# A change to a kernel

A Trainium2 kernel in Tile for eight cores. Each change is traced through the code before it is run; then its result is given, and at the end why.

## The inputs

From the reference program:

~~~python
kernel_name = 'mk_macaron_d1_jaxref_r8_3186ab'
~~~

The reference program's inputs, by name, type and shape, before any split over the cores:

~~~text
L0_attn_x: bfloat16 [8, 256, 256]
L0_attn_Wu: bfloat16 [256, 256]
L0_attn_bu: bfloat16 [256]
L0_attn_Wv: bfloat16 [256, 256]
L0_attn_bv: bfloat16 [256]
L0_attn_Wg1: bfloat16 [64, 256]
L0_attn_bg1: bfloat16 [64]
L0_attn_Wg2: bfloat16 [256, 64]
L0_attn_bg2: bfloat16 [256]
L0_attn_conv_w: bfloat16 [256, 1, 3]
L0_attn_conv_b: bfloat16 [256]
L0_ffn_gate_w: bfloat16 [64, 256]
L0_ffn_e_bias: bfloat16 [64]
L0_ffn_w1: bfloat16 [64, 128, 256]
L0_ffn_w2: bfloat16 [64, 256, 128]
L0_ffn_shared_up_w: bfloat16 [512, 256]
L0_ffn_shared_down_w: bfloat16 [256, 512]
~~~

## The kernel

This version passes the check below.

~~~python
import contextlib
import numpy as np
from concourse import mybir, bass
from concourse.replica_groups import PhysicalAddress, get_dma_mask_from_physical, logical_to_physical_core_id
F32 = mybir.dt.float32
F16 = mybir.dt.float16
BF = mybir.dt.bfloat16
ALU = mybir.AluOpType
ACT = mybir.ActivationFunctionType
AX = mybir.AxisListType
GROUPS = [list(range(8))]
BIG = 1024.0
def input_shard_spec():
    ax = ("core_a", "core_b", "hbm")
    return {
        "L0_attn_x": (ax, None, None),
        "L0_ffn_w1": (ax, None, None),
        "L0_ffn_w2": (ax, None, None),
    }
def _consts():
    p = np.arange(128)
    k, e = p // 8, p % 8
    same = e[:, None] == e[None, :]
    lte = (same & (k[:, None] > k[None, :])).astype(np.float32)
    j, h, sl = np.meshgrid(np.arange(4), np.arange(2), np.arange(64), indexing="ij")
    es = (j + 4 * h).reshape(-1)
    iote = np.where(e[:, None] == es[None, :], sl.reshape(-1)[None, :], -1.0)
    row0 = (np.arange(16) % 2) * 1024 + (np.arange(16) // 2) * 128
    dkcol = np.diff(row0, prepend=0)[k].astype(np.float32)[:, None]
    c16 = np.concatenate([lte, iote, dkcol], axis=1).astype(np.float16)
    dm = np.zeros((128, 4, 8), np.float32)
    for jj in range(4):
        dm[p, jj, jj + 4 * (p // 64)] = 1.0
    sp = (p % 64).astype(np.float32)[:, None]
    c32 = np.concatenate([dm.reshape(128, 32), sp, 255.0 - sp, np.zeros((128, 2), np.float32)], axis=1).astype(np.float32)
    lt = np.zeros((8, 8, 2), np.float32)
    lt[:, :, 0] = -1.0 * (np.arange(8)[None, :] < np.arange(8)[:, None])
    lt[:, 0, 1] = 255.0 - BIG
    lt = lt.reshape(8, 16)
    return c16, c32, lt
def kernel(tc, ins, outs):
    nc = tc.nc
    ET = mybir.EngineType
    consts = [nc.inline_tensor(c, name=f"cst{i}") for i, c in enumerate(_consts())]
    with tc.sbuf_pool(name="sb", bufs=1) as sb, tc.psum_pool(name="pmm", bufs=6) as pmm, \
            tc.psum_pool(name="py", bufs=1) as pyp, \
            tc.manual_schedule(engines={ET.PE, ET.DVE, ET.Activation, ET.Pool, ET.SP}):
        _body(tc, nc, ins, outs, sb, pmm, pyp, consts)
def _body(tc, nc, ins, outs, sb, pmm, pyp, consts):
    out = outs[0]
    c16_d, c32_d, lt_d = consts
    MM = nc.tensor.matmul
    TR = nc.tensor.transpose
    V = nc.vector
    A = nc.scalar
    P = nc.gpsimd
    def T(name, shape, dt, tag=None):
        return sb.tile(shape, dt, name=name, tag=tag or name)
    def PS(name, shape=(128, 512), dt=F32):
        return pmm.tile(list(shape), dt, name=name, tag="mm")
    zero = T("zero", [128, 1], F32)
    P.memset(zero[:], 0.0)
    mhalf = T("mhalf", [128, 1], F32)
    P.memset(mhalf[:], -0.5)
    Mp = [T(f"Mp{L}", [128, 136], F16) for L in range(2)]
    opened = {}
    cb = T("cb", [128, 128], BF)
    P.memset(cb[:], 1.0)
    P.affine_select(out=cb[:], in_=cb[:], compare_op=ALU.is_equal, fill=0.0, base=0, pattern=[[-1, 128]], channel_multiplier=1)
    def open_ffn(L):
        tab = nc.dram_tensor(f"tab{L}", [2048, 264], F16)
        cnt_all = T(f"ca{L}", [64, 8, 2], F32)
        yd_all = [T(f"ya{L}_{j}", [128, 8, 256], F16) for j in range(4)]
        shared = [tab[:], Mp[L][:, 8:136], cnt_all[:]] + [y[:] for y in yd_all]
        stack = contextlib.ExitStack()
        cc = stack.enter_context(tc.collective(replica_groups=GROUPS, shared_outs=shared, sems=9))
        opened[L] = stack, cc, tab, cnt_all, yd_all
    open_ffn(0)
    for L in range(2):
        P.memset(Mp[L][:, 0:8], 0.0)
    x_sb = T("x_sb", [128, 2, 256], BF)
    nc.sync.dma_start(out=x_sb[:], in_=ins["L0_attn_x"][0].rearrange("(a p) d -> p a d", p=128))
    gw = T("gw", [64, 256], BF)
    nc.sync.dma_start(out=gw[:], in_=ins["L0_ffn_gate_w"].rearrange("(r e) d -> e r d", e=8))
    ebb = T("ebb", [128, 64], BF)
    nc.sync.dma_start(out=ebb[:], in_=ins["L0_ffn_e_bias"][None, :].to_broadcast([128, 64]))
    A.preload_act_table(ACT.Sigmoid)
    w1s = T("w1s", [128, 8, 256], BF)
    nc.sync.dma_start(out=w1s[:], in_=ins["L0_ffn_w1"].rearrange("e i d -> i e d"))
    sus = T("sus", [128, 4, 256], BF)
    nc.sync.dma_start(out=sus[:], in_=ins["L0_ffn_shared_up_w"].rearrange("(c p) d -> p c d", p=128))
    c16 = T("c16", [128, 641], F16)
    nc.sync.dma_start(out=c16[:], in_=c16_d[:])
    c32 = T("c32", [128, 36], F32)
    nc.sync.dma_start(out=c32[:], in_=c32_d[:])
    pid = nc.sync.partition_id()
    ltm = T("ltm", [64, 16], F32)
    nc.sync.dma_start(out=ltm[:], in_=lt_d[bass.ds(pid, 1), :].to_broadcast([64, 16]))
    w2s = T("w2s", [128, 8, 256], BF)
    sds = T("sds", [128, 2, 512], BF)
    wus = T("wus", [128, 2, 256], BF)
    wvs = T("wvs", [128, 2, 256], BF)
    wg1s = T("wg1s", [64, 256], BF)
    wg2s = T("wg2s", [128, 2, 64], BF)
    smb = T("smb", [128, 16], BF)
    P.memset(smb[:], 0.0)
    cbr = T("cbr", [1, 256], BF)
    idb = cb[:]
    dmask = c32[:, 0:32]
    sp = c32[:, 32:33]
    spq = c32[:, 33:34]
    lte = c16[:, 0:128]
    iote = c16[:, 128:640]
    dkcol = c16[:, 640:641]
    def load_w2():
        V.memset(w2s[0:1, 0, 0:1], 0.0)
        nc.sync.dma_start(out=w2s[:], in_=w2v[:])
    def small_loads():
        P.memset(smb[:, 0:2], 0.0)
        nc.sync.dma_start(out=smb[:, 0:2], in_=ins["L0_attn_bu"].rearrange("(c p) -> p c", p=128))
        nc.sync.dma_start(out=smb[:, 2:4], in_=ins["L0_attn_bv"].rearrange("(c p) -> p c", p=128))
        nc.sync.dma_start(out=smb[:, 4:6], in_=ins["L0_attn_bg2"].rearrange("(c p) -> p c", p=128))
        nc.sync.dma_start(out=smb[0:64, 6:7], in_=ins["L0_attn_bg1"][:, None])
        nc.sync.dma_start(out=smb[:, 8:14].rearrange("p (c j) -> p c j", c=2), in_=ins["L0_attn_conv_w"].rearrange("(c p) o j -> p c (o j)", p=128))
        nc.sync.dma_start(out=cbr[:], in_=ins["L0_attn_conv_b"][None, :])
    def load_sd():
        P.memset(sds[0:1, 0, 0:1], 0.0)
        nc.sync.dma_start(out=sds[:], in_=ins["L0_ffn_shared_down_w"].rearrange("(c p) s -> p c s", p=128))
    def load_attn():
        nc.sync.dma_start(out=wus[:], in_=ins["L0_attn_Wu"].rearrange("(c p) d -> p c d", p=128))
        nc.sync.dma_start(out=wvs[:], in_=ins["L0_attn_Wv"].rearrange("(c p) d -> p c d", p=128))
        nc.sync.dma_start(out=wg1s[:], in_=ins["L0_attn_Wg1"][:])
        nc.sync.dma_start(out=wg2s[:], in_=ins["L0_attn_Wg2"].rearrange("(c p) h -> p c h", p=128))
    w2v = ins["L0_ffn_w2"].rearrange("e (p c) i -> p e (c i)", c=2)
    onesb = T("onesb", [128, 128], BF)
    P.memset(onesb[:], 1.0)
    id16 = T("id16", [128, 128], F16)
    id32 = T("id32", [128, 128], F32)
    triones = T("triones", [128, 256], F16)
    tri = triones[:, 0:128]
    ones16 = triones[:, 128:256]
    trix = T("trix", [128, 128], F16)
    gct = [T(f"gct{L}", [128, 129], F16) for L in range(2)]
    P.memset(ones16, 1.0)
    P.tensor_copy(id16[:], idb)
    trii_t = T("trii", [128, 128], F16)
    trii = trii_t[:]
    P.affine_select(out=trii, in_=ones16, compare_op=ALU.is_ge, fill=0.0, base=0, pattern=[[1, 128]], channel_multiplier=-1)
    cntt = [T(f"cnt{L}", [64, 2], F32) for L in range(2)]
    for L in range(2):
        P.memset(cntt[L][:, 1:2], 1.0)
    def build_consts():
        P.tensor_tensor(trix[:], ones16, trii, op=ALU.subtract)
        P.tensor_scalar(tri, id16[:], scalar1=-(BIG + 1.0), scalar2=None, op0=ALU.mult)
        P.tensor_tensor(tri, tri, trii, op=ALU.add)
        for L in range(2):
            P.tensor_copy(gct[L][:, 128:129], dkcol)
        P.tensor_copy(id32[:], idb)
    ones32 = T("ones32", [128, 256], F32)
    xp = T("xp", [128, 2, 258], F16)
    eb = T("eb", [128, 64], F32)
    sm = T("sm", [128, 16], F32)
    gcT = T("gcT", [128, 2, 64], F32)
    w1T = T("w1T", [128, 2, 8, 128], BF)
    w2T = T("w2T", [128, 8, 256], BF)
    suT = T("suT", [128, 2, 512], BF)
    sdT = T("sdT", [128, 4, 256], BF)
    wg1T = T("wg1T", [128, 2, 64], BF)
    wg2T = T("wg2T", [64, 256], BF)
    diag = T("diag", [128, 2, 3, 128], BF)
    def wtr(blocks):
        ps = PS("pw", (128, 1024), BF)
        off = 0
        for b in blocks:
            n = b.shape[0]
            m = b.shape[1]
            TR(ps[0:m, off:off + n], b, idb[0:n, 0:n])
            off += n
        return ps[0:m, 0:off]
    def su_w():
        A.copy(suT[:].rearrange("p a b -> p (a b)"), wtr([sus[:, c, dk * 128:(dk + 1) * 128] for dk in range(2) for c in range(4)]))
    def w1_w():
        for dk in range(2):
            A.copy(w1T[:, dk].rearrange("p a b -> p (a b)"), wtr([w1s[:, e, dk * 128:(dk + 1) * 128] for e in range(8)]))
    def w2_w(h, cp):
        ps = wtr([w2s[:, e, c * 128:(c + 1) * 128] for e in range(h * 4, h * 4 + 4) for c in range(2)])
        cp(w2T[:, h * 4:(h + 1) * 4, :].rearrange("p a b -> p (a b)"), ps)
    def sd_w(h):
        V.tensor_copy(sdT[:, 2 * h:2 * h + 2].rearrange("p a b -> p (a b)"), wtr([sds[:, dc, c * 128:(c + 1) * 128] for c in (2 * h, 2 * h + 1) for dc in range(2)]))
    wuv = T("wuv", [128, 2, 2, 256], BF)
    wuT, wvT = wuv[:, 0], wuv[:, 1]
    def attn_tr1(k):
        w = (wus, wvs)[k]
        ps = PS("pw", (128, 1024), BF)
        for dk in range(2):
            for rc in range(2):
                o = (dk * 2 + rc) * 128
                TR(ps[:, o:o + 128], w[:, rc, dk * 128:(dk + 1) * 128], idb)
        return ps
    def attn_tr2(ps):
        for dk in range(2):
            TR(ps[:, 512 + dk * 64:512 + (dk + 1) * 64], wg1s[:, dk * 128:(dk + 1) * 128], idb[0:64, 0:64])
        for rc in range(2):
            TR(ps[0:64, 640 + rc * 128:768 + rc * 128], wg2s[:, rc, :], idb)
    def attn_ev(p1, p2):
        V.tensor_copy(wuv[:, 0].rearrange("p a b -> p (a b)"), p1[:, 0:512])
        V.tensor_copy(wuv[:, 1].rearrange("p a b -> p (a b)"), p2[:, 0:512])
        V.tensor_copy(wg1T[:].rearrange("p a b -> p (a b)"), p2[:, 512:640])
        V.tensor_copy(wg2T[:], p2[0:64, 640:896])
    def attn_consts():
        P.tensor_copy(sm[:], smb[:])
        for c in range(2):
            for j in range(3):
                A.activation(diag[:, c, j, :], idb, ACT.Copy, scale=sm[:, 8 + c * 3 + j:9 + c * 3 + j])
    gc = T("gc", [64, 256], F32)
    gsum = T("gsum", [64, 1], F32)
    gmean = T("gmean", [64, 1], F32)
    def gate_dve(k):
        if k == 0:
            V.reduce_sum(gsum[:], gw[:], axis=AX.X)
        else:
            V.tensor_scalar(gmean[:], gsum[:], scalar1=1.0 / 256, scalar2=None, op0=ALU.mult)
            V.tensor_scalar(gc[:], gw[:], scalar1=gmean[:, 0:1], scalar2=None, op0=ALU.subtract)
    def gate_pe():
        pgc = PS("pgc")
        for dk in range(2):
            TR(pgc[:, dk * 64:(dk + 1) * 64], gc[:, dk * 128:(dk + 1) * 128], id32[0:64, 0:64])
        A.copy(gcT[:].rearrange("p a b -> p (a b)"), pgc[:, 0:128])
    def ln(L, src, a, end=True):
        s6 = T(f"st{L}{a}", [128, 6], F32)
        mv = T(f"mv{L}{a}", [128, 2], F32)
        ve = T(f"ve{L}{a}", [128, 1], F32)
        rstd = T(f"rstd{L}{a}", [128, 1], F32)
        def aggr():
            V.bn_aggr(mv[:], s6[:])
        def eps():
            V.tensor_scalar(ve[:], mv[:, 1:2], scalar1=1e-5, scalar2=None, op0=ALU.add)
            P.tensor_tensor(rstd[:], ve[:], mhalf[:], op=ALU.pow)
        V.bn_stats(s6[:], src)
        if end:
            aggr()
            eps()
        return mv, rstd, aggr, eps
    def ln_apply(dst, src, mr):
        V.tensor_scalar(dst, src, scalar1=mr[0][:, 0:1], scalar2=mr[1][:, 0:1], op0=ALU.subtract, op1=ALU.mult)
    def dummy(tile, n, w=128):
        for _ in range(n):
            MM(tile[:, 0:w], onesb[:], suT[:, 0, 0:w], start=True, stop=True)
    py = [pyp.tile([128, 256], F32, name=f"py{a}", tag=f"y{a}") for a in range(2)]
    def front0():
        xh = T("xh0", [128, 2, 256], F16)
        s = T("s0", [128, 2, 64], F32)
        src = [x_sb[:, a, :] for a in range(2)]
        pT = [PS("pT", (128, 2, 128), BF) for a in range(2)]
        pgT = PS("pgT", (128, 2, 64), BF)
        gTb = T("gTb", [128, 2, 64], BF)
        xT = [T(f"xTb{a}", [128, 2, 128], BF) for a in range(2)]
        for dk in range(2):
            TR(pT[0][:, dk, :], x_sb[:, 0, dk * 128:(dk + 1) * 128], idb)
        A.copy(xT[0][:], pT[0][:])
        for dk in range(2):
            TR(pgT[:, dk, :], gw[:, dk * 128:(dk + 1) * 128], idb[0:64, 0:64])
        A.copy(gTb[:], pgT[:])
        for dk in range(2):
            TR(pT[1][:, dk, :], x_sb[:, 1, dk * 128:(dk + 1) * 128], idb)
        A.copy(xT[1][:], pT[1][:])
        pgs = PS("pgs")
        for dk in range(2):
            MM(pgs[:, 0:64], onesb[:], gTb[:, dk, :], start=(dk == 0), stop=(dk == 1))
        gsn = T("gsn", [128, 64], F32)
        A.mul(gsn[:], pgs[:, 0:64], -1.0)
        mr = [ln(0, src[a], a) for a in range(2)]
        V.tensor_copy(eb[:].rearrange("p (e r) -> p e r", e=8), ebb[:].rearrange("p (r e) -> p e r", e=8))
        pl = [PS("pl") for a in range(2)]
        lg = T("lg", [128, 2, 64], F32)
        for a in range(2):
            for dk in range(2):
                MM(pl[a][:, 0:64], xT[a][:, dk, :], gTb[:, dk, :], start=(dk == 0), stop=(dk == 1))
            V.scalar_tensor_tensor(lg[:, a, :], gsn[:], mr[a][0][:, 0:1], pl[a][:, 0:64], op0=ALU.mult, op1=ALU.add)
            A.activation(s[:, a, :], lg[:, a, :], ACT.Sigmoid, scale=mr[a][1][:, 0:1])
        for a in range(2):
            MM(py[a][:], idb, x_sb[:, a, :], start=True, stop=True)
        for a in range(2):
            if a == 0:
                ln_apply(xh[:, a, :], src[a], mr[a])
            else:
                nm = T("nmF", [128, 1], F32)
                V.tensor_scalar(nm[:], mr[a][0][:, 0:1], scalar1=mr[a][1][:, 0:1], scalar2=-1.0, op0=ALU.mult, op1=ALU.mult)
                A.activation(xh[:, a, :], src[a], ACT.Identity, bias=nm[:, 0:1], scale=mr[a][1][:, 0:1])
        w1_w()
        rt = router(0, s)
        f = rt["f"]
        f("sc", 0)
        send_xh(0, xh, 0)
        f("sc", 1, P)
        send_xh(0, xh, 1)
        build_consts()
        f("m8", 0, 0, 8)
        f("m8", 1, 0, 8)
        for n in ("gs", "t8", "gn", "scm"):
            for a in range(2):
                f(n, a)
        for a in range(2):
            f("k8", a)
        load_w2()
        for a in range(2):
            f("mp", a)
        return rt, xh
    def xh_T(xh, xhT, a):
        pxh = PS("pxh", (128, 2, 128), F16)
        for dk in range(2):
            TR(pxh[:, dk, :], xh[:, a, dk * 128:(dk + 1) * 128], id16[:])
        A.copy(xhT[:, :, a * 128:(a + 1) * 128], pxh[:])
    def send_xh(L, xh, a):
        stack, cc, tab, cnt_all, yd_all = opened[L]
        tv = tab[:].rearrange("(a r p) f -> r a p f", r=8, a=2)
        sem = cc.sems[8 * a]
        inc = cc.remote_dma_broadcast_einops(tv[:, a, :, 0:256], xh[:, a, :], remote_sem=sem, repeat="R p f -> S R p f")
        cc.wait_inc(sem, inc, acquire=[tab[a * 1024:(a + 1) * 1024, 0:256]])
    def router(L, s):
        sc = T(f"sc{L}", [128, 2, 64], F32)
        m8 = T(f"m8{L}", [128, 2, 8, 8], F32)
        gs = T(f"gs{L}", [128, 2, 8], F32)
        t8 = T(f"t8{L}", [128, 2, 8], F32)
        gneg = T(f"gn{L}", [128, 2, 8], F32)
        scm = T(f"scm{L}", [128, 2, 64], F32)
        k8 = T(f"k8{L}", [128, 2, 8], F32)
        mpA = T(f"ma{L}", [128, 2, 8, 8], F16)
        mpay = T(f"mp{L}", [128, 2, 64], F16)
        gpay = T(f"gp{L}", [128, 2, 8, 8], F16)
        def f_sc(a, eng=V):
            eng.tensor_tensor(sc[:, a], s[:, a], eb[:], op=ALU.add)
        def f_m8(a, g0, g1):
            for g in range(g0, g1):
                V.max(m8[:, a, g, :], sc[:, a].rearrange("p (e r) -> p r e", e=8)[:, g])
        def f_gs(a):
            V.tensor_tensor(gs[:, a], m8[:, a, :, 0], m8[:, a, :, 1], op=ALU.add)
        def f_t8(a):
            V.max(t8[:, a, :], gs[:, a])
        def f_gn(a):
            V.tensor_scalar(gneg[:, a], gs[:, a], scalar1=t8[:, a, 3:4], scalar2=-1e30, op0=ALU.is_lt, op1=ALU.mult)
        def f_scm(a):
            V.tensor_tensor(scm[:, a].rearrange("p (e g) -> p e g", e=8), sc[:, a].rearrange("p (e g) -> p e g", e=8), gneg[:, a, None, :].to_broadcast([128, 8, 8]), op=ALU.add)
        def f_k8(a):
            V.max(k8[:, a, :], scm[:, a, :])
        def f_mp(a):
            V.tensor_scalar(mpA[:, a].rearrange("p r e -> p e r"), scm[:, a].rearrange("p (e r) -> p e r", e=8), scalar1=k8[:, a, 5:6], scalar2=None, op0=ALU.is_ge)
        def f_mq(a):
            V.tensor_scalar(mpay[:, a, :], scm[:, a, :], scalar1=k8[:, a, 5:6], scalar2=None, op0=ALU.is_ge)
        loc = locals()
        return dict(f=lambda n, *a: loc["f_" + n](*a), s=s, scm=scm, k8=k8, mpA=mpA, mpay=mpay, gpay=gpay)
    def back(L, rt, xh):
        s, scm, k8, mpA, mpay, gpay, f = (rt[k] for k in ("s", "scm", "k8", "mpA", "mpay", "gpay", "f"))
        stack, cc, tab, cnt_all, yd_all = opened[L]
        Mall = Mp[L][:, 8:136].rearrange("p (r f) -> p r f", r=8)
        if True:
            tv = tab[:].rearrange("(a r p) f -> r a p f", r=8, a=2)
            inc = cc.remote_dma_broadcast_einops(Mall.rearrange("p r (a e) -> p r a e", a=2), mpA[:], remote_sem=cc.sems[1], rearrange="R p a S e -> S p R a e")
            cc.wait_inc(cc.sems[1], inc, acquire=[Mp[L][:, 8:136]])
            f("mq", 0)
            f("mq", 1)
            xhT = T(f"xhT{L}", [128, 2, 256], F16)
            if L == 0:
                for a in range(2):
                    xh_T(xh, xhT, a)
            else:
                xhT = rt["xhT"]
            hs = T(f"hs{L}", [128, 4, 256], F16)
            def shared_up(c2):
                psu = PS("psu", (128, 2, 256))
                for cc_ in range(2):
                    c = c2 * 2 + cc_
                    for dk in range(2):
                        MM(psu[:, cc_, :], suT[:, dk, c * 128:(c + 1) * 128], xhT[:, dk, :], start=(dk == 0), stop=(dk == 1))
                return psu
            def shared_act(c2, psu):
                rs = T(f"rs{L}_{c2}", [128, 2, 256], F32, f"rs{c2}")
                A.activation(rs[:], psu[:], ACT.Relu, scale=0.5 ** 0.5)
                A.activation(hs[:, c2 * 2:c2 * 2 + 2, :], rs[:], ACT.Square)
            def shared_down():
                for c in range(4):
                    for a in range(2):
                        yield MM(py[a][:], hs[:, c, a * 128:(a + 1) * 128], sdT[:, c, :], start=False, stop=False, skip_group_check=True)
            sd_iter = shared_down()
            def sd(n):
                for _ in range(n):
                    next(sd_iter)
            psu = []
            if L == 0:
                su_w()
            else:
                psu = [shared_up(0)]
            Mf = Mp[L][:, 8:136]
            Ms = Mp[L][:, 0:128]
            pc = PS("pc")
            for a in range(2):
                MM(pc[0:64, 0:2], mpay[:, a, :], ones16[:, 0:2], start=(a == 0), stop=(a == 1))
            cnt = cntt[L]
            A.copy(cnt[:, 0:1], pc[0:64, 0:1])
            inc = cc.remote_dma_broadcast_einops(cnt_all[:], cnt[:], remote_sem=cc.sems[3], repeat="R p f -> S p R f")
            cc.wait_inc(cc.sems[3], inc, acquire=[cnt_all[:]])
            vv = T(f"vv{L}", [128, 2, 64], F32)
            ws = T(f"ws{L}", [128, 2], F32)
            for a in range(2):
                V.scalar_tensor_tensor(vv[:, a, :], scm[:, a, :], k8[:, a, 5:6], s[:, a, :], op0=ALU.is_ge, op1=ALU.mult, accum_out=ws[:, a:a + 1])
            wt = T(f"wt{L}", [128, 2], F32)
            V.tensor_scalar(wt[:], ws[:], scalar1=1e-20, scalar2=0.8, op0=ALU.add, op1=ALU.mult)
            rw = T(f"rw{L}", [128, 2], F32)
            V.reciprocal(rw[:], wt[:])
            def gates(halves):
                for a in halves:
                    o = gpay[:, a].rearrange("p r e -> p e r")
                    v = vv[:, a].rearrange("p (e r) -> p e r", e=8)
                    if L == 0:
                        V.tensor_scalar(o, v, scalar1=rw[:, a:a + 1], scalar2=None, op0=ALU.mult)
                    else:
                        A.activation(o, v, ACT.Copy, scale=rw[:, a:a + 1])
            if L == 1:
                gates((0,))
            ptot = PS("ptot")
            MM(ptot[:, 0:128], ones16, Mf, start=True, stop=True)
            junk = T(f"jk{L}", [128, 128], F16)
            ce = T(f"ce{L}", [128, 1], F32)
            V.scalar_tensor_tensor(junk[:], ptot[:, 0:128], 1.0, lte, op0=ALU.mult, op1=ALU.mult, accum_out=ce[:])
            lct = PS("lct")
            MM(lct[:, 0:128], Mf, trii, start=True, stop=False)
            MM(lct[:, 0:128], Ms, trix[:], start=False, stop=True)
            A.copy(gct[L][:, 0:128], lct[:, 0:128])
            if L == 1:
                gates((1,))
            ppT = PS("ppT")
            MM(ppT[0:64, 0:256], mpay[:, 0, :], triones[:], start=True, stop=False)
            MM(ppT[0:64, 128:256], mpay[:, 1, :], tri, start=False, stop=True)
            g0 = T(f"g0{L}", [128, 512], F16)
            idx = T(f"idx{L}", [128, 4], mybir.dt.int32)
            cj = T(f"cj{L}", [128, 4], F32)
            xd = [T(f"xd{L}_{j}", [128, 264], F16) for j in range(4)]
            base = T(f"base{L}", [64, 1], F32)
            bt = T(f"bt{L}", [64, 16], F32)
            posT = T(f"pt{L}", [64, 256], mybir.dt.uint8)
            V.tensor_scalar(g0[:, 0:128], iote[:, 0:128], scalar1=ce[:, 0:1], scalar2=None, op0=ALU.is_ge)
            if L == 0:
                gates((0, 1))
            inc = cc.remote_dma_broadcast_einops(tv[:, :, :, 256:264], gpay[:], remote_sem=cc.sems[2], rearrange="R p a S e -> S R a p e")
            cc.wait_inc(cc.sems[2], inc, acquire=[tab[:, 256:264]])
            if L == 0:
                load_sd()
            def positions():
                V.scalar_tensor_tensor(bt[:], cnt_all[:].rearrange("p r f -> p (r f)"), 1.0, ltm[:], op0=ALU.mult, op1=ALU.mult, accum_out=base[:])
                A.activation(posT[:], ppT[0:64, 0:256], ACT.Relu, bias=base[:, 0:1], scale=-1.0)
            if L == 1:
                positions()
                shared_act(0, psu[0])
            dm = PS("dm")
            def fill(n):
                dummy(dm, n)
            for j in range(4):
                p = PS("pr", (128, 129))[:]
                if L == 1 and j == 1:
                    fill(2)
                MM(p, g0[:, j * 128:(j + 1) * 128], gct[L][:], start=True, stop=True)
                V.tensor_scalar(junk[:], p[:, 0:128], scalar1=sp, scalar2=0.0, op0=ALU.is_le, op1=ALU.add, accum_out=cj[:, j:j + 1])
                V.tensor_scalar(idx[:, j:j + 1], p[:, 128:129], scalar1=cj[:, j:j + 1], scalar2=2047.0, op0=ALU.add, op1=ALU.min)
                if j == 0:
                    psu.append(shared_up(L))
                P.indirect_dma_start(out=xd[j][:], out_offset=None, in_=tab[:], in_offset=bass.IndirectOffsetOnAxis(ap=idx[:, j:j + 1], axis=0))
                if j == 0:
                    V.tensor_scalar(g0[:, 128:512], iote[:, 128:512], scalar1=ce[:, 0:1], scalar2=None, op0=ALU.is_ge)
                    if L == 0:
                        positions()
            if L == 1:
                fill(2)
            scr = nc.dram_tensor(f"scr{L}", [2, 4, 8, 256], mybir.dt.uint8)
            nc.sync.dma_start(out=scr[:].rearrange("h j r t -> (h j r) t"), in_=posT[:])
            posB = [T(f"pb{L}_{j}", [128, 8, 256], mybir.dt.uint8, f"pb{j}") for j in range(4)]
            C = [T(f"C{L}_{j}", [128, 8, 256], F16, f"C{j}") for j in range(4)]
            def load_pos(j):
                if j >= 2:
                    P.memset(posB[j][0:1, 0, 0:1], 0.0)
                nc.sync.dma_start(out=posB[j][:], in_=scr[:, j].rearrange("h r t -> h (r t)")[:, None, :].to_broadcast([2, 64, 2048]))
            if L == 0:
                load_attn()
            for j in range(2):
                load_pos(j)
            def make_C(j, h):
                V.tensor_scalar(C[j][:, 4 * h:4 * h + 4], posB[j][:, 4 * h:4 * h + 4], scalar1=spq, scalar2=None, op0=ALU.is_equal)
            if L == 0:
                shared_act(0, psu[0])
                psu.append(shared_up(1))
                shared_act(1, psu[1])
                w2_w(0, V.tensor_copy)
                w2_w(1, V.tensor_copy)
            else:
                shared_act(1, psu[1])
            gt = T(f"gt{L}", [128, 4, 8], F32)
            gate = T(f"gate{L}", [128, 4], F32)
            yd = [T(f"yd{L}_{j}", [128, 256], F16) for j in range(4)]
            xdT = [T(f"xdT{L}_{j}", [128, 2, 128], F16) for j in range(4)]
            h16 = [T(f"h{L}_{j}", [128, 128], F16) for j in range(4)]
            def s_px(j):
                px = PS("px", (128, 2, 128), F16)
                for dk in range(2):
                    TR(px[:, dk, :], xd[j][:, dk * 128:(dk + 1) * 128], id16[:])
                A.copy(xdT[j][:], px[:])
                V.scalar_tensor_tensor(gt[:, j, :], xd[j][:, 256:264], 1.0, dmask[:, j * 8:(j + 1) * 8], op0=ALU.mult, op1=ALU.mult, accum_out=gate[:, j:j + 1])
            def s_pu(j):
                pu = PS("pu")
                for h in range(2):
                    for dk in range(2):
                        MM(pu[:, h * 64:(h + 1) * 64], w1T[:, dk, j + 4 * h, :], xdT[j][:, dk, h * 64:(h + 1) * 64], start=(dk == 0), stop=(dk == 1))
                r = T(f"r{L}_{j}", [128, 128], F32, f"r{j}")
                A.activation(r[:], pu[:, 0:128], ACT.Relu)
                A.activation(h16[j][:], r[:], ACT.Square)
            def s_pd(j):
                p = PS("pd")
                for h in range(2):
                    MM(p[h * 64:(h + 1) * 64, 0:256], h16[j][:, h * 64:(h + 1) * 64], w2T[:, j + 4 * h, :], start=True, stop=True)
                A.activation(yd[j][:].rearrange("q (p c) -> q c p", c=2), p[:, 0:256].rearrange("q (c p) -> q c p", c=2), ACT.Copy, scale=gate[:, j:j + 1])
                inc = cc.remote_dma_broadcast_einops(yd_all[j][:], yd[j][:], remote_sem=cc.sems[4 + j], repeat="R p f -> S p R f")
                cc.wait_inc(cc.sems[4 + j], inc, acquire=[yd_all[j][:]])
                if (L, j) in ((0, 1), (0, 2)):
                    load_pos(j + 1)
                if (L, j) in ((1, 0), (1, 1)):
                    load_pos(j + 2)
            def comb(a, j, R0=0, R1=8, c0=0, c1=256):
                for R in range(R0, R1):
                    MM(py[a][:, c0:c1], C[j][:, R, a * 128:(a + 1) * 128], yd_all[j][:, R, c0:c1], start=False, stop=False, skip_group_check=True)
            if L == 0:
                fill(12)
                s_px(0)
                sd_w(0)
                fill(3)
                gate_dve(0)
                s_pu(0)
                fill(5)
                s_px(1)
                gate_dve(1)
                sd_w(1)
                fill(1)
                s_pd(0)
                make_C(0, 0)
                s_pu(1)
                s_px(2)
                make_C(0, 1)
                p1 = attn_tr1(0)
                sd(2)
                fill(4)
                s_pd(1)
                s_pu(2)
                s_px(3)
                make_C(1, 0)
                p2 = attn_tr1(1)
                sd(2)
                fill(3)
                s_pd(2)
                s_pu(3)
                make_C(1, 1)
                attn_tr2(p2)
                comb(0, 0, 0, 5)
                s_pd(3)
                comb(0, 0, 5, 8)
                sd(4)
                small_loads()
                attn_ev(p1, p2)
            else:
                sd(7)
                s_px(0)
                sd(1)
                fill(3)
                s_pu(0)
                s_px(1)
                fill(6)
                s_pd(0)
                make_C(0, 0)
                s_pu(1)
                make_C(0, 1)
                fill(5)
                s_pd(1)
                s_px(2)
                fill(2)
                s_pu(2)
                s_px(3)
                make_C(1, 0)
                comb(0, 0, 0, 4)
                s_pd(2)
                s_pu(3)
                make_C(1, 1)
                comb(0, 0, 4, 8)
                comb(1, 0, 0, 4)
                s_pd(3)
                comb(1, 0, 4, 8)
            for j in (2, 3):
                for h in range(2):
                    make_C(j, h)
            if L == 0:
                P.memset(ones32[:], 1.0)
                P.memset(xp[:], 0.0)
                attn_consts()
            for a, j in ((1, 0), (0, 1), (1, 1), (0, 2), (0, 3))[L:]:
                comb(a, j)
            return comb
    def mid(comb):
        H = [slice(0, 128), slice(128, 256)]
        xh = T("xhA", [128, 2, 256], F16)
        hT = T("hT", [64, 2, 128], F16)
        sg, vb, vg, ug, cs = (T(n, [128, 2, 256], F32) for n in ("sg", "vb", "vg", "ug", "cs"))
        go = T("go", [128, 2, 256], F16)
        pxh, pu, pv, pgt = {}, {}, {}, {}
        def xp_T(a):
            pxh[a] = PS("pxh", (128, 2, 128), F16)
            for dk in range(2):
                TR(pxh[a][:, dk, :], xh[:, a, dk * 128:(dk + 1) * 128], id16[:])
            A.copy(xp[:, :, 1 + a * 128:129 + a * 128], pxh[a][:])
        def lin(ps, w, a):
            for rc in range(2):
                for dk in range(2):
                    MM(ps[:, rc, :], w[:, dk, rc * 128:(rc + 1) * 128], xp[:, dk, 1 + a * 128:129 + a * 128], start=(dk == 0), stop=(dk == 1))
        def proj(a):
            ph = PS("ph")
            for dk in range(2):
                MM(ph[0:64, 0:128], wg1T[:, dk, :], xp[:, dk, 1 + a * 128:129 + a * 128], start=(dk == 0), stop=(dk == 1))
            A.activation(hT[:, a, :], ph[0:64, 0:128], ACT.Relu, bias=sm[0:64, 6:7])
            pv[a] = PS("pv", (128, 2, 128))
            lin(pv[a], wvT, a)
            A.activation(vb[:, 0, H[a]], pv[a][:, 0, :], ACT.Identity, bias=sm[:, 2:3])
            if a == 1:
                conv(0, (2,))
            pgt[a] = PS("pgt", (128, 2, 128))
            for rc in range(2):
                MM(pgt[a][:, rc, :], wg2T[:, rc * 128:(rc + 1) * 128], hT[:, a, :], start=True, stop=True)
            for rc in range(2):
                A.activation(sg[:, rc, H[a]], pgt[a][:, rc, :], ACT.Sigmoid, bias=sm[:, 4 + rc:5 + rc])
            A.activation(vb[:, 1, H[a]], pv[a][:, 1, :], ACT.Identity, bias=sm[:, 3:4])
            if a == 1:
                uv(0)
                mr[0] = ln("B", py[0][:], 0, end=False)
                A.copy(x2[:, 0], py[0][:])
            pu[a] = PS("pu", (128, 2, 128))
            lin(pu[a], wuT, a)
        def vgate(a):
            for rc in range(2):
                P.tensor_tensor(vg[:, rc, H[a]], vb[:, rc, H[a]], sg[:, rc, H[a]], op=ALU.mult)
        def scan(a):
            for rc in range(2):
                V.scalar_tensor_tensor(ug[:, rc, H[a]], pu[a][:, rc, :], sm[:, rc:rc + 1], sg[:, rc, H[a]], op0=ALU.add, op1=ALU.mult)
            for rc in range(2):
                if a == 1:
                    mr[0][2 + rc]()
                V.tensor_tensor_scan(cs[:, rc, H[a]], ones32[:, 0:128], ug[:, rc, H[a]], 0.0 if a == 0 else cs[:, rc, 127:128], op0=ALU.mult, op1=ALU.add)
        def gout(a):
            for rc, eng in ((0, V if a else P), (1, V)):
                eng.tensor_tensor(go[:, rc, H[a]], cs[:, rc, H[a]], vg[:, rc, H[a]], op=ALU.mult)
        def conv(a, js):
            if 1 in js:
                MM(py[a][:], onesb[0:1, :], cbr[:], start=False, stop=False, skip_group_check=True)
            for dk in range(2):
                for j in js:
                    MM(py[a][:, dk * 128:(dk + 1) * 128], xp[:, dk, j + a * 128:j + a * 128 + 128], diag[:, dk, j, :], start=False, stop=False, skip_group_check=True)
        def uv(a):
            for rc in range(2):
                MM(py[a][:], go[:, rc, H[a]], wuT[:, rc, :], start=False, stop=True, skip_group_check=True)
        x2 = T("x2", [128, 2, 256], F32)
        mr = {}
        gch, gcm, wgh, wgm = (T(n, [128, 2, 64], BF) for n in ("gch", "gcm", "wgh", "wgm"))
        pwg = PS("pwg", (128, 2, 64))
        def split(hi, lo, src):
            A.copy(hi[:], src)
            V.tensor_tensor(lo[:], src, hi[:], op=ALU.subtract)
        def gate_u():
            for rc in range(2):
                for n, (g, dc) in enumerate((g, dc) for g in (gch, gcm) for dc in range(2)):
                    MM(pwg[:, rc, :], wus[:, dc, rc * 128:(rc + 1) * 128], g[:, dc, :], start=(n == 0), stop=(n == 3))
        mrA = [ln("A", py[0][:], 0), None]
        ln_apply(xh[:, 0, :], py[0][:], mrA[0])
        comb(1, 2)
        gate_pe()
        comb(1, 3, 0, 4)
        xp_T(0)
        comb(1, 3, 4, 8)
        dm = PS("dm")
        mrA[1] = ln("A", py[1][:], 1)
        split(gch, gcm, gcT[:])
        proj(0)
        vgate(0)
        ln_apply(xh[:, 1, :], py[1][:], mrA[1])
        scan(0)
        gout(0)
        conv(0, (0, 1))
        gate_u()
        xp_T(1)
        split(wgh, wgm, pwg[:])
        proj(1)
        vgate(1)
        conv(1, (0, 1, 2))
        scan(1)
        gout(1)
        s = T("s1", [128, 2, 64], F32)
        xh1 = T("xh1", [128, 2, 256], F16)
        xhT = T("xhT1", [128, 2, 256], F16)
        rt = router(1, s)
        rt["xhT"] = xhT
        f = rt["f"]
        def logits_T(a):
            pT = PS("pT", (128, 2, 128))
            for dk in range(2):
                TR(pT[:, dk, :], x2[:, a, dk * 128:(dk + 1) * 128], id32[:])
            xT = T(f"xT{a}", [128, 2, 128], F32)
            A.copy(xT[:], pT[:])
            return xT
        def logits(pl, xT, stop):
            for dk in range(2):
                MM(pl[:, 0:64], xT[:, dk, :], gcT[:, dk, :], start=(dk == 0), stop=(stop and dk == 1))
        def score(a, pl):
            A.activation(s[:, a, :], pl[:, 0:64], ACT.Sigmoid, scale=mr[a][1][:, 0:1])
        def norm_pre(a):
            nm = T(f"nm{a}", [128, 1], F32)
            V.tensor_scalar(nm[:], mr[a][0][:, 0:1], scalar1=mr[a][1][:, 0:1], scalar2=-1.0, op0=ALU.mult, op1=ALU.mult)
            return nm
        def norm(a, src, nm):
            A.activation(xh1[:, a, :], src, ACT.Identity, bias=nm[:, 0:1], scale=mr[a][1][:, 0:1])
            send_xh(1, xh1, a)
        pl = [PS("pl"), PS("pl")]
        A.copy(x2[:, 1], py[1][:])
        xT0 = logits_T(0)
        xT1 = logits_T(1)
        logits(pl[0], xT0, True)
        uv(1)
        logits(pl[1], xT1, False)
        for n, (w, rc) in enumerate((w, rc) for w in (wgh, wgm) for rc in range(2)):
            MM(pl[1][:, 0:64], go[:, rc, H[1]], w[:, rc, :], start=False, stop=(n == 3))
        score(0, pl[0])
        norm(0, x2[:, 0], norm_pre(0))
        mr[1] = ln("B", py[1][:], 1, end=False)
        f("sc", 0)
        mr[1][2]()
        f("m8", 0, 0, 1)
        mr[1][3]()
        f("m8", 0, 1, 8)
        nm1 = norm_pre(1)
        score(1, pl[1])
        norm(1, py[1][:], nm1)
        f("sc", 1)
        f("gs", 0)
        f("m8", 1, 0, 4)
        f("t8", 0)
        f("m8", 1, 4, 8)
        for n0, n1 in (("gn", "gs"), ("scm", "t8"), ("k8", "gn"), ("mp", "scm")):
            f(n1, 1)
            f(n0, 0)
        f("k8", 1)
        f("mp", 1)
        xh_T(xh1, xhT, 0)
        xh_T(xh1, xhT, 1)
        return rt, xh1
    rt, xh = front0()
    comb = back(0, rt, xh)
    opened[0][0].close()
    open_ffn(1)
    rt, xh = mid(comb)
    comb = back(1, rt, xh)
    opened[1][0].close()
    ov = out.rearrange("r (a p) d -> p r a d", p=128)
    x3 = [T(f"x3{a}", [128, 256], BF) for a in range(2)]
    fin = [T(f"fin{a}", [128, 8, 256], BF) for a in range(2)]
    with tc.collective(replica_groups=GROUPS, shared_outs=[f[:] for f in fin], sems=2) as cc:
        V.tensor_copy(x3[0][:], py[0][:])
        comb(1, 2)
        comb(1, 3)
        A.copy(x3[1][:], py[1][:])
        for arm in tc.SwitchCoreId([mybir.EngineType.Pool, mybir.EngineType.SP], n=128):
            rank = arm.logical % 8
            first = arm.logical - rank
            phys = [logical_to_physical_core_id(first + r, arm.node_id_4) for r in range(8)]
            if rank == 0:
                cc.wait_entry_barrier(synchronizes=[f[:] for f in fin])
                for a in range(2):
                    cc.wait_inc(cc.sems[a], sum(bin(get_dma_mask_from_physical(phys[r], phys[0])).count("1") for r in range(1, 8)), acquire=[fin[a][:]])
                for a in range(2):
                    nc.sync.dma_start(out=ov[:, 0, a, :], in_=x3[a][:])
                    nc.sync.dma_start(out=ov[:, 1:8, a, :], in_=fin[a][:, 1:8])
            else:
                to = PhysicalAddress.from_phys(phys[0], node_id=arm.node_id_4)
                mask = get_dma_mask_from_physical(phys[rank], phys[0])
                for a in range(2):
                    cc.remote_dma(fin[a][:, rank, :], x3[a][:], remote_sem=cc.sems[a], pid=to.pnc, routing_id=to.rid, dma_engine_mask=mask)
~~~

## The check

Each version is built for the chip and then run in the instruction-level simulator with its race detector on. The run must end, and the outputs must be finite and agree with the reference within bounds. A version can fail by a data race, a semaphore race, a deadlock, NaN or inf, wrong values, a read of memory that it has not written, or a refusal by the build. The simulator fills memory that was never written with NaN and refuses most reads of bytes that still belong to an earlier tile. Tile gives a tile its slot at its first write; tiles of one tag take their slots in the order in which the code first writes them, while other ready work may be reordered; a deadlock over slots is found when the kernel is built.

## Change 1, to the kernel above

~~~diff
--- before.py
+++ after.py
@@ -60,8 +60,6 @@
         return pmm.tile(list(shape), dt, name=name, tag="mm")
     zero = T("zero", [128, 1], F32)
     P.memset(zero[:], 0.0)
-    mhalf = T("mhalf", [128, 1], F32)
-    P.memset(mhalf[:], -0.5)
     Mp = [T(f"Mp{L}", [128, 136], F16) for L in range(2)]
     opened = {}
     cb = T("cb", [128, 128], BF)
@@ -229,13 +227,11 @@
     def ln(L, src, a, end=True):
         s6 = T(f"st{L}{a}", [128, 6], F32)
         mv = T(f"mv{L}{a}", [128, 2], F32)
-        ve = T(f"ve{L}{a}", [128, 1], F32)
         rstd = T(f"rstd{L}{a}", [128, 1], F32)
         def aggr():
             V.bn_aggr(mv[:], s6[:])
         def eps():
-            V.tensor_scalar(ve[:], mv[:, 1:2], scalar1=1e-5, scalar2=None, op0=ALU.add)
-            P.tensor_tensor(rstd[:], ve[:], mhalf[:], op=ALU.pow)
+            P.tensor_scalar(rstd[:], mv[:, 1:2], scalar1=1e-5, scalar2=-0.5, op0=ALU.add, op1=ALU.pow)
         V.bn_stats(s6[:], src)
         if end:
             aggr()
~~~

### Trace

1. Hunks, in order.
 - Hunk 1 removes `mhalf = T("mhalf", [128, 1], F32)` and `P.memset(mhalf[:], -0.5)`: one SBUF tag, for a tile of 4 bytes per partition, and one Pool instruction at the start.
 - Hunk 2a removes `ve`, a [128,1] F32 tag per `ln` call: (0,0), (0,1), (A,0), (A,1), (B,0), (B,1), so six tags.
 - Hunk 2b replaces a VectorE add plus a Pool `tensor_tensor` pow by one Pool `tensor_scalar` reading `mv[:, 1:2]`, with immediates 1e-5 and -0.5, writing `rstd`. No PSUM bank, semaphore call or pool count is touched.

2. Does any line still name the removed tiles? `mhalf` occurred in its allocation, its memset and the old pow only. `ve` occurred in its allocation, the add and the pow only. No later read of either name remains. `zero` and its memset stay. SBUF use shrinks and every tag has its own slot, so space closes here.

3. Who writes `mv[:, 1:2]` before Pool reads it? `aggr()` runs `V.bn_aggr(mv[:], s6[:])`, filling both columns with mean and variance; `V.bn_stats(s6[:], src)` filled all six columns of `s6` first. For (0,0), (0,1), (A,0) and (A,1), `end=True` traces `aggr()` and then `eps()`. For (B,0), `scan(1)` traces `mr[0][2 + rc]()`: rc=0 gives index 2, `aggr`, and rc=1 gives index 3, `eps`. For (B,1), the calls are `mr[1][2]()`, then one `m8` step, then `mr[1][3]()`. In all six the write is traced before the read.

4. The producer-consumer edge changes engine: VectorE to VectorE to Pool becomes VectorE to Pool. Is that edge ordered? `mv` is a pool tile and its accesses are ordinary operands, so Tile records a read-after-write dependency and emits the semaphore. `manual_schedule` lists engines, and no hand-written `wait_ge` guarded `ve` or `mv`; the collective's `cc.wait_inc` calls concern other buffers. Six `mv` tags with distinct names are each written once, so no later VectorE write can overtake Pool's read. The race suspicion closes on `T(f"mv{L}{a}", ...)`.

5. Does removing the VectorE add expose another hazard? It sat between `bn_aggr` and later VectorE uses of `mv[:, 0:1]`, such as `V.scalar_tensor_tensor(lg[:, a, :], gsn[:], mr[a][0][:, 0:1], ...)`. The Trainium skill warns, on its VectorE page, that a pointer scalar written by the preceding VectorE instruction can be read stale unless a semaphore or an intervening operation separates them. Here the dependency on `mv` is visible to Tile, which owns the semaphores, so the spacer was not the guard. For a=0 of `front0`, the second `ln` and the `eb` copy also come between.

6. Can the Pool queue now block? Take `ln("A", py[0][:], 0)`: Pool's `rstd` waits for `bn_aggr`, which depends on `py[0]` and earlier VectorE work. Formerly it waited for the add directly behind that `bn_aggr`, so the new wait is met strictly earlier. For (B,1), Pool formerly waited behind `f("m8", 0, 0, 1)` as well; now only `aggr`. Pool's sequence is otherwise unchanged apart from one memset less. No new cycle arises.

7. Are the operands legal on Pool? `mv` and `rstd` are F32 SBUF tiles at partition 0 with 128 partitions; `mv[:, 1:2]` starts 4 bytes into the tile, a multiple of its element size. PSUM, which Pool cannot touch, is read only by `V.bn_stats` when `src` is `py[a]`. `P.tensor_scalar(tri, id16[:], scalar1=-(BIG + 1.0), ..., op0=ALU.mult)` shows the instruction form on Pool, and `ALU.pow` was evaluated on Pool by the removed line. What is new is the pair add then pow with two immediates. The Trainium skill does not say which operation pairs Pool's `tensor_scalar` accepts; this remains the residual risk, without a printed line against it.

8. Are the values the same? For `op0=add`, `op1=pow` the result is (var + 1e-5)^(-0.5). With variance 0.25, both forms give about 2.0. The operands are fp32 in both versions; the old `ve` store was F32, so no rounding to a narrower type disappears. The base is at least about 1e-5 because variance is nonnegative, so no NaN arises. The exponent is -0.5 and not the base.

9. Consumers of `rstd` keep their name: `mr[1][:, 0:1]` in `ln_apply`, and `mr[a][1][:, 0:1]` in `score`, `norm_pre`, the `nmF` line of `front0` and the activation scales. The returned tuple `mv, rstd, aggr, eps` keeps its indices.

10. Weighing: ordering, initialization, space and arithmetic close. The riskiest new access is Pool's read of `mv[:, 1:2]`, closed by `V.bn_aggr(mv[:], s6[:])` and Tile's tracking. The only remaining doubt is a refusal of the add/pow pair on Pool. The forecast is a pass.

Verdict before the run: it passes the check (chance of passing: 91 in 100).

### Result

The version was refused by the build.

~~~text
AssertionError: tensor_scalar on nc.gpsimd: op0=add and op1=pow must each be one of bypass, add, subtract, mult, max, min, is_equal, is_gt, is_ge, is_le, is_lt, the Pool engine's TENSOR_SCALAR op set (neuron-cc: NCC_IXCG966 "Instruction engine check failed (Pool)"; a bit-vector op pair is a Vector-engine-only form there, NCC_IBIR766). not_equal and the bit-vector ops run on nc.vector.tensor_scalar; divide, pow, mod and abs_max on neither engine's tensor_scalar
~~~

## Trying a fix

The message names `op0=add` and `op1=pow`, the pair in the new line of `eps()`. `add` is in Pool's printed set; `pow` is not, and the message excludes it on VectorE's `tensor_scalar` too. Step 7 left this pair as a doubt, but the removed line showed `ALU.pow` only in the `tensor_tensor` form. The first `ln` call, in `front0()`, already meets the refusal; the `ln("A", ...)` and `ln("B", ...)` calls share the line. No other printed `tensor_scalar` names `pow`. A repair has to supply the exponent as a tensor, so `mhalf` and its memset must return. The add can remain a Pool `tensor_scalar` on `mv[:, 1:2]`, written into `rstd` and raised there in place. `ve` and the VectorE add stay removed; moving the pair to VectorE would be refused as well.

~~~diff
--- before.py
+++ after.py
@@ -61,4 +61,6 @@
     zero = T("zero", [128, 1], F32)
     P.memset(zero[:], 0.0)
+    mhalf = T("mhalf", [128, 1], F32)
+    P.memset(mhalf[:], -0.5)
     Mp = [T(f"Mp{L}", [128, 136], F16) for L in range(2)]
     opened = {}
@@ -232,5 +234,6 @@
             V.bn_aggr(mv[:], s6[:])
         def eps():
-            P.tensor_scalar(rstd[:], mv[:, 1:2], scalar1=1e-5, scalar2=-0.5, op0=ALU.add, op1=ALU.pow)
+            P.tensor_scalar(rstd[:], mv[:, 1:2], scalar1=1e-5, scalar2=None, op0=ALU.add)
+            P.tensor_tensor(rstd[:], rstd[:], mhalf[:], op=ALU.pow)
         V.bn_stats(s6[:], src)
         if end:
~~~

Both instruction forms are accepted: `add` is in the listed set, and the pow form built before. The in-place write has a printed model in `P.tensor_tensor(tri, tri, trii, op=ALU.add)`. Tile orders the two accesses to `rstd`, and all operands start at partition 0, so each Q7 core rereads only its own partitions. Arithmetic stays fp32. `mhalf` costs a slot of 32 bytes per partition, while six `ve` tags stay gone. A second hidden fault is unlikely. Chance of passing: 94 in 100.

The patched version passed the check.

The run confirms that the build accepts the split pair and that the check passes; nothing ran on a chip. The patch cures the fault. It gives up the single instruction and the removal of `mhalf`. The statement above that a repair has to supply the exponent as a tensor, "so `mhalf` and its memset must return", is too strong. Within the pow form any [128,1] F32 tile holding -0.5 would serve, and a repair could also drop pow, for example with `V.reciprocal` followed by a `Sqrt` activation; no run tried either. The add could also stand on VectorE, writing `rstd`; no run tried that.

## Why change 1 failed

The deciding rule comes from the build's message: legality on Pool goes by operation and instruction form together, and an operation accepted in `tensor_tensor` may be absent from the `tensor_scalar` set. Neither shapes, data nor ordering enter into it. Before the change, `P.tensor_tensor(rstd[:], ve[:], mhalf[:], op=ALU.pow)` kept these lines legal, because it took the exponent as a tensor operand.

On a chip. The build refuses this version, so no program exists and nothing reaches a chip.

The trace in hindsight. Step 7 went wrong. It noticed that the add/pow pair was new, but it took legality from two different lines: the `tri` line for the form `P.tensor_scalar`, and the removed `op=ALU.pow` for the operation. The `tri` line shows only `mult` on Pool's `tensor_scalar`; the removed line shows pow only under `tensor_tensor`. Neither shows pow in the new form. Step 10 then called the gap a residual doubt and forecast a pass.

The old code held a hint. It spent a constant tile and a memset on an exponent that an immediate could have carried, had the form allowed it, and no `tensor_scalar` in the first kernel, on either engine, uses pow. This is a hint, not proof; the message states the rule. The `ve` tile and the VectorE add were no such hint: the patched version passes without them.

The other steps concern ordering, space and values, and the refusal does not bear on them.

To carry over. When a change moves an operation to another instruction form or to another engine, check each operation against the set allowed for that engine and that instruction form; pow working in `tensor_tensor` does not make it legal in `tensor_scalar`.
